# A change to a kernel

A Trainium2 kernel in raw Bass. Each change is traced through the code before it is run; then its result is given, and at the end why.

## The inputs

From the reference program:

~~~python
kernel_name = 'mk_gnn_preln_d4_gnn_r32_98f1df'
~~~

The reference program's inputs, by name, type and shape:

~~~text
x: float32 [50000, 64]
src: int32 [50000]
dst: int32 [50000]
edge_attr_64: float32 [50000, 64]
edge_weight: float32 [50000]
edge_weight1: float32 [50000, 1]
L0_gnn_W_f: float32 [192, 64]
L0_gnn_b_f: float32 [64]
L0_gnn_W_s: float32 [192, 64]
L0_gnn_b_s: float32 [64]
L1_gnn_W1: float32 [129, 64]
L1_gnn_b1: float32 [64]
L1_gnn_W2: float32 [64, 64]
L1_gnn_b2: float32 [64]
L2_gnn_W1l: float32 [64, 320]
L2_gnn_b1l: float32 [320]
L2_gnn_W1r: float32 [64, 320]
L2_gnn_b1r: float32 [320]
L2_gnn_att1: float32 [5, 64]
L2_gnn_bias1: float32 [64]
L2_gnn_W2l: float32 [64, 320]
L2_gnn_b2l: float32 [320]
L2_gnn_W2r: float32 [64, 320]
L2_gnn_b2r: float32 [320]
L2_gnn_att2: float32 [5, 64]
L2_gnn_bias2: float32 [64]
L2_gnn_Wfc: float32 [64, 64]
L2_gnn_bfc: float32 [64]
L3_gnn_W: float32 [64, 64]
L3_gnn_b: float32 [64]
L3_gnn_gamma: float32 [64]
L3_gnn_beta: float32 [64]
~~~

## The kernel

This version passes the check below. Parts that the changes do not touch are left out, as marked.

~~~python
from contextlib import ExitStack
import concourse.bass as bass
from concourse import mybir
F32 = mybir.dt.float32
BF16 = mybir.dt.bfloat16
I32 = mybir.dt.int32
ALU = mybir.AluOpType
ACT = mybir.ActivationFunctionType
AX = mybir.AxisListType
ds = bass.ds
P = 128
N = 50000
E = 50000
C = 64
H = 5
HC = H * C
TILES = 392
FULL = N // P
REST = N - FULL * P
BLK = 4
PAIRS = TILES // (2 * BLK)
# ... lines 22 to 24 left out
RINGS = 7
EXTRA = 200
RING = 4
CT = 98
# ... lines 29 to 37 left out
SLOPE = 0.2
BIG = 1.0e30
NQ = 5
STRIP = 32
# ... lines 42 to 48 left out
    def sem(self, name):
        self.sems.append(self.nc.alloc_semaphore(name))
        return self.sems[-1]
# ... lines 52 to 71 left out
        self.eng, self.sem, self.n = eng, sem, 0
# ... lines 73 to 76 left out
def build(nc, io, out):
    top = ExitStack()
    with top:
        def sb(name, shape, dt=F32, ctx=top):
            return ctx.enter_context(nc.sbuf_tensor(name, shape, dt))
# ... lines 82 to 86 left out
        hsT_d = dram("hsT_d", (2 * PAIRS, 2 * C, 2 * P))
# ... lines 88 to 97 left out
        src_i = sb("src_i", [P, TILES], I32)
        dst_i = sb("dst_i", [P, TILES], I32)
# ... lines 100 to 119 left out
        wcat = [sb(f"wcat{g}", [P, NQ, P]) for g in range(2)]
        bcat = [sb(f"bcat{g}", [P, 2, NQ]) for g in range(2)]
        acat = [sb(f"acat{g}", [P, NQ + 1, STRIP]) for g in range(2)]
# ... lines 123 to 152 left out
def setup(nc, io, S):
    acc, acc3, ident, ones, iota_n, iota_b = (S[k] for k in ("acc", "acc3", "ident", "ones", "iota_n", "iota_b"))
    dstf, rel, src_i, dst_i, gate = (S[k] for k in ("dstf", "rel", "src_i", "dst_i", "gate"))
    lo_i, extra_i, extra_n, extra_lo, eps, dst_d = (S[k] for k in ("lo_i", "extra_i", "extra_n", "extra_lo", "eps", "dst_d"))
    with Phase(nc) as ctx:
        def sb(name, shape, dt=F32):
            return ctx.enter_context(nc.sbuf_tensor(name, shape, dt))
        def sem(name):
            return ctx.sem((name))
# ... lines 162 to 166 left out
        lo, hi, more, upto, base = (sb(n, [1, TILES]) for n in ("lo", "hi", "more", "upto", "base"))
# ... lines 168 to 177 left out
        ends = ctx.enter_context(nc.psum_tensor("ends", [1, TILES], F32))
        lo_all = ctx.enter_context(nc.psum_tensor("lo_all", [P, TILES], F32))
        turned_col = ctx.enter_context(nc.psum_tensor("turned_col", [P, 2, 4], F32))
        counted = ctx.enter_context(nc.psum_tensor("counted", [P, 2, EXTRA], F32))
# ... lines 182 to 192 left out
        weights = []
# ... lines 194 to 196 left out
        for t, name in enumerate(("L0_gnn_W_f", "L0_gnn_W_s")):
            cols = slice(t * C, (t + 1) * C)
# ... lines 199 to 204 left out
        for half in range(2):
            at = slice(half * C, (half + 1) * C)
# ... lines 207 to 210 left out
        for g in range(2):
# ... lines 212 to 223 left out
            for s, side in enumerate("lr"):
                bias = w[f"L2_gnn_b{n}{side}"]
# ... lines 226 to 231 left out
            rows = att.rearrange("h (a c) -> a (h c)", a=1)
# ... lines 233 to 235 left out
            for to, h in enumerate((0, 1, 2, 3, 2, 3, 4, 4, 0, 1)):
                at = slice(3 * STRIP + to, 3 * STRIP + to + 1)
# ... lines 238 to 246 left out
        for half in range(2):
            at = slice(half * C, (half + 1) * C)
# ... lines 249 to 253 left out
        for half in range(2):
            at = slice(half * C, (half + 1) * C)
# ... lines 256 to 258 left out
        with nc.Block() as block:
# ... lines 260 to 299 left out
            def _(dve):
# ... lines 301 to 325 left out
                chain(nc.vector.tensor_copy(dst_i[:, :], clipped[:, :]))
# ... lines 327 to 333 left out
                chain(nc.vector.tensor_copy(hi_i[:, :], ends[:, :]))
# ... lines 335 to 371 left out
                dve.wait_ge(s_weights, 16 * len(weights))
# ... lines 373 to 388 left out
                for g in range(2):
                    low = S["wcat"][g][C:P]
                    chain(nc.vector.tensor_tensor(low[:, 3:5, :], low[:, 3:5, :], S["wl"][g][C:P, 0:2 * P].rearrange("p (q c) -> p q c", q=2), ALU.add))
                    chain(nc.vector.tensor_tensor(low[:, 2, C:P], low[:, 2, C:P], S["wl"][g][C:P, 2 * P:HC], ALU.add))
                    chain(nc.vector.tensor_tensor(S["bcat"][g][:, 0, :], S["bcat"][g][:, 0, :], S["bcat"][g][:, 1, :], ALU.add))
                    chain(nc.vector.tensor_scalar(S["bcat"][g][:, 0, :], S["bcat"][g][:, 0, :], 1.0 - SLOPE, None, ALU.mult))
                    chain(nc.vector.tensor_scalar(att_row[g][:, :], att_row[g][:, :], SLOPE, None, ALU.mult))
                    chain(nc.vector.tensor_tensor(att_row[g][:, :], att_row[g][:, :], S["wcat"][g][:, :, :].rearrange("p q c -> p (q c)"), ALU.mult))
                    heads = att_row[g][:, :].rearrange("p (h c) -> p h c", c=C)
                    for to, of in ((0, 0), (2, 8), (4, 2), (6, 4), (8, 6)):
                        chain(nc.vector.tensor_reduce(S["acat"][g][:, NQ, to:to + 2], heads[:, of:of + 2, :], AX.X, ALU.add))
# ... lines 400 to 402 left out
                    chain(nc.vector.tensor_scalar(S["lin_b"][g][:, :], S["lin_b"][g][:, :], SLOPE, None, ALU.mult))
            @block.tensor
            def _(pe):
# ... lines 406 to 413 left out
                nc.tensor.matmul(ends[:, :], ident[:, P - 1:P], clipped[:, :], start=True, stop=True).then_inc(s_ends, 1)
# ... lines 415 to 417 left out
                for c in range(4):
                    for n, row in enumerate((upto, hi)):
                        mm = nc.tensor.matmul(turned_col[0:CT, n, c:c + 1], row[0:1, c * CT:(c + 1) * CT], ones[0:1, 0:1], start=True, stop=True)
                mm.then_inc(s_ends, 1)
                pe.wait_ge(s_need, 4)
                for n, left in enumerate((None, wide_diff)):
                    for c in range(4):
                        mm = nc.tensor.matmul(counted[:, n, :], ones[0:CT, :] if left is None else left[:, c, :], passed[:, c, :],
                                              start=(c == 0), stop=(c == 3))
                mm.then_inc(s_ends, 1)
def node_pass(nc, S, layer):
    acc3, h_d, x_d, eps, deg_out = S["acc3"], S["h_d"], S["x_d"], S["eps"], S["deg_out"]
    groups = TILES // GRP
    with Phase(nc) as ctx:
        def sem(name):
            return ctx.sem((f"{name}{layer}"))
        def sb(name, shape):
            return [ctx.enter_context(nc.sbuf_tensor(f"{name}{layer}_{k}", shape, F32)) for k in range(2)]
# ... lines 436 to 447 left out
        with nc.Block() as block:
            @block.vector
            def _(dve):
# ... lines 451 to 455 left out
                def body(j, first):
                    for k in range(2):
                        x = acc3[:, ds((2 * j + k) * GRP, GRP), :]
                        nc.vector.tensor_reduce(mean[k][:, :], x, AX.X, ALU.add).then_inc(n_mean[k], 1)
                    for k in range(2):
                        x = acc3[:, ds((2 * j + k) * GRP, GRP), :]
# ... lines 462 to 475 left out
                    for k in range(2):
                        x = acc3[:, ds((2 * j + k) * GRP, GRP), :]
# ... lines 478 to 480 left out
                        if layer == 3:
# ... lines 482 to 485 left out
                            nc.vector.tensor_tensor(sq[k][:, :, :], h[k][:, :, :], bc(dsc[:, ds((2 * j + k) * GRP, GRP)]),
# ... lines 487 to 489 left out
            def _(act):
# ... lines 491 to 493 left out
                def body(j, first):
# ... lines 495 to 499 left out
                    for k in range(2):
# ... lines 501 to 503 left out
                        nc.scalar.activation(rstd[k][:, :], var[k][:, :], ACT.Sqrt, bias=eps[:, 0:1], scale=1.0 / C).then_inc(n_std[k], 1)
                    for k in range(2):
# ... lines 506 to 512 left out
                        nc.scalar.activation(h[k][:, :, :], xc[k][:, :, :], ACT.Relu).then_inc(n_h[k], 1)
                loop(act, groups // 2, body)
            @block.sync
            def _(sp):
                def body(j, first):
                    for k in range(2):
                        g = 2 * j + k
                        if layer == 3:
                            sp.wait_ge(n_add[k], j + 1)
                            sp.dma_start(x_rows[ds(g, 1)].rearrange("g p b c -> (g p) b c"), xs[k][:, :, :]).then_inc(n_out[k], 16)
                            sp.wait_ge(n_dg[k], j + 1)
                            sp.dma_start(h_rows[ds(g, 1)].rearrange("g p b c -> (g p) b c"), sq[k][:, :, :]).then_inc(n_out[k], 16)
                        else:
                            sp.wait_ge(n_h[k], j + 1)
                            sp.dma_start(h_rows[ds(g, 1)].rearrange("g p b c -> (g p) b c"), h[k][:, :, :]).then_inc(n_out[k], 16)
                            if layer == 2:
                                sp.dma_start(x_rows[ds(g, 1)].rearrange("g p b c -> (g p) b c"), acc3[:, ds(g * GRP, GRP), :]).then_inc(n_out[k], 16)
# ... lines 530 to 540 left out
class NodeSums:
    def __init__(self, nc, S, ctx, name, width, more=None):
        self.nc, self.S, self.width, self.more = nc, S, width, more
        self.sums_to = S["acc_h"] if width == C + H else S["acc3"]
        self.hots = [ctx.enter_context(nc.sbuf_tensor(f"hot_{name}_{k}", [P, BLK, WIN * P], F32)) for k in range(2)]
        self.parts = [ctx.enter_context(nc.psum_tensor(f"part_{name}_{k}", [P, 2, WIN, MOVED], F32)) for k in range(2)]
        self.apart, self.hot_ready, self.summed, self.added = (ctx.sem(f"{n}_{name}") for n in ("apart", "hot_ready", "summed", "added"))
    def hot(self, act, n, k):
        need(act, self.summed, BLK * (n - 1))
        for t in range(BLK):
            ins = self.nc.scalar.activation(self.hots[k][:, t, :], self.S["iota_n"][:, :], ACT.Abs, scale=-1.0,
                                            bias=self.S["rel"][:, ds(n * BLK + t, 1)])
        ins.then_inc(self.apart, 1)
        act.wait_ge(self.apart, n + 1)
        self.nc.scalar.activation(self.hots[k][:, :, :], self.hots[k][:, :, :], ACT.Relu, scale=-1.0, bias=1.0).then_inc(self.hot_ready, 1)
    def multiply(self, pe, n, k, m):
        need(pe, self.hot_ready, n + 1)
        for t in range(BLK):
            if t % 2 == 0:
                need(pe, self.added, BLK * (n - 1) + t + 2)
            for w in range(WIN):
                mm = self.nc.tensor.matmul(self.parts[t // 2][:, t % 2, w, :], self.hots[k][:, t, w * P:(w + 1) * P], m[:, t, :],
                                           start=True, stop=True)
            if t % 2:
                mm.then_inc(self.summed, 2)
    def windows(self, dve, n):
        return self.nc.values_load_multi_w_load_instructions(self.S["lo_i"][0:1, ds(n * BLK, BLK)], engines=(dve.engine,),
                                                             min_val=0, max_val=TILES - 1)[1]
    def add(self, dve, n, los):
        for t in range(BLK):
            if t % 2 == 0:
                dve.wait_ge(self.summed, BLK * n + t + 2)
            need(dve, self.added, BLK * n + t)
            part = self.parts[t // 2]
            x = self.sums_to[:, ds(los[t], WIN), :]
            ins = self.nc.vector.tensor_tensor(x, x, part[:, t % 2, :, 0:x.shape[2]], ALU.add)
            if self.more is not None:
# ... lines 578 to 591 stand in the diff
    m_rows = m_d.rearrange("(g b p) c -> g p b c", p=P, b=BLK)
    LAST_E = E - (NB - 1) * BLK * P
    with Phase(nc) as ctx:
        name = "e0"
        def sem(n):
            return ctx.sem(f"{n}_{name}")
        def ring(n, shape, count=RINGS):
            return [ctx.enter_context(nc.sbuf_tensor(f"{n}_{name}_{k}", shape, F32)) for k in range(count)]
        def ps(n, shape, count=2):
            return [ctx.enter_context(nc.psum_tensor(f"{n}_{name}_{k}", shape, F32)) for k in range(count)]
        z, att, m = ring("z", [P, BLK, 2 * C]), ring("att", [P, BLK, C]), ring("m", [P, BLK, MOVED])
        zT, aT = ring("zT", [P, BLK * P], 2), ring("aT", [P, 2 * P], 2)
        ef, sg, ab, ln = (ring(n, [P, BLK, C], 2) for n in ("ef", "sg", "ab", "ln"))
        zTp, aTp, pre = ps("zTp", [P, BLK * P], 1)[0], ps("aTp", [P, 2 * P], 1)[0], ps("pre", [P, 2, 4, 2 * C])
        sums = NodeSums(nc, S, ctx, name, C)
        gathered, att_in, m_out = ([sem(f"{n}_{k}_") for k in range(RINGS)] for n in ("gathered", "att_in", "m_out"))
        z_used, zT_ready, att_used, aT_ready, pre_ready, m_ready = (
            sem(n) for n in ("z_used", "zT_ready", "att_used", "aT_ready", "pre_ready", "m_ready"))
        f_step, s_step, sg_ready, soft_ready, s_blank = (sem(n) for n in ("f_step", "s_step", "sg_ready", "soft_ready", "s_blank"))
        def by_half(x):
            return x[:, :, :].rearrange("p (q h) c -> p h q c", h=2)
        with nc.Block() as block:
            @block.gpsimd
            def _(pool):
                gather_rows(nc, S, pool, h_d, (S["src_i"], S["dst_i"]), z, z_used, gathered)
            @block.sync
            def _(sp):
                def load(n, u):
                    k = u % RINGS
                    need(sp, att_used, n - RINGS + 1)
                    sp.dma_start(att[k][:, :, :], io["edge_attr_64"][ds(n * BLK * P, BLK * P), :].rearrange("(b p) c -> p b c", p=P)).then_inc(att_in[k], 32)
# ... lines 623 to 627 left out
                def store(n, u):
                    sp.wait_ge(m_ready, n + 1)
                    sp.dma_start(m_rows[ds(n, 1)].rearrange("g p b c -> (g p) b c")[:, :, 0:C], m[u % RINGS][:, :, 0:C]).then_inc(m_out[u % RINGS], 16)
# ... lines 631 to 647 left out
            def _(pe):
                def turn(n, u, i):
                    k = u % RINGS
                    pe.wait_ge(gathered[k], 32 * BLK * (2 * i + u // RINGS + 1))
# ... lines 652 to 654 left out
                    tr.then_inc(z_used, 1)
# ... lines 656 to 660 left out
                def project(n, u):
# ... lines 662 to 667 left out
                    for half in range(2):
                        nc.tensor.matmul(pre[k][:, half, 0:2, :].rearrange("p q c -> p (q c)"), S["ones3"][:, :], S["bias3"][:, :], start=True, stop=False,
                                         skip_group_check=True)
                    for t in range(BLK):
                        nc.tensor.matmul(pre[k][:, t % 2, t // 2, :], zT[k][:, t * P:(t + 1) * P], S["w0"][:, :], start=False, stop=False,
                                         skip_group_check=True)
                    for t in range(BLK):
                        rows, q = slice(t % 2 * C, (t % 2 + 1) * C), t // 2
                        mm = nc.tensor.matmul(pre[k][:, t % 2, q, :], aT[k][rows, q * P:(q + 1) * P], S["w0a"][rows, :], start=False, stop=True,
                                              skip_group_check=True)
                    mm.then_inc(pre_ready, 1)
# ... lines 679 to 690 left out
            def _(act):
                def copies(n, u):
                    k = u % 2
                    act.wait_ge(z_used, n + 1)
                    need(act, pre_ready, n - 1)
                    nc.scalar.copy(zT[k][:, :], zTp[:, :]).then_inc(zT_ready, 1)
                    act.wait_ge(att_used, n + 1)
                    nc.scalar.copy(aT[k][:, :], aTp[:, :]).then_inc(aT_ready, 1)
                def gates(n, u):
# ... lines 700 to 703 left out
                    nc.scalar.activation(by_half(ef[k]), pre[k][:, :, 0:2, 0:C], ACT.Exp, scale=-1.0).then_inc(f_step, 1)
                    act.wait_ge(s_step, 2 * n + 1)
                    nc.scalar.activation(ab[k][:, :, :], ab[k][:, :, :], ACT.Exp, scale=-1.0).then_inc(s_step, 1)
                    act.wait_ge(f_step, 2 * n + 1)
                    nc.scalar.activation(ef[k][:, :, :], ef[k][:, :, :], ACT.Ln, bias=1.0).then_inc(f_step, 1)
                    act.wait_ge(s_step, 2 * n + 2)
                    nc.scalar.activation(ln[k][:, :, :], ab[k][:, :, :], ACT.Ln, bias=1.0).then_inc(sg_ready, 1)
                    act.wait_ge(f_step, 2 * n + 2)
                    for t in range(BLK):
                        nc.scalar.activation(sg[k][:, t, :], ef[k][:, t, :], ACT.Exp, scale=-1.0,
                                             bias=S["gate"][:, ds(n * BLK + t, 1)]).then_inc(sg_ready, 1)
# ... lines 715 to 724 left out
            def _(dve):
# ... lines 726 to 729 left out
                def message(n, u):
                    k = u % 2
                    dve.wait_ge(sg_ready, (BLK + 1) * n + 1)
                    for half in range(2):
                        part = by_half(ln[k])[:, half]
                        nc.vector.scalar_tensor_tensor(out=part, in0=pre[k][:, half, 0:2, C:2 * C], scalar=0.0, in1=part,
# ... lines 736 to 753 left out
def plain_edges(nc, io, S):
# ... lines 755 to 758 left out
    with Phase(nc) as ctx:
        name = "e1"
        def sem(n):
            return ctx.sem(f"{n}_{name}")
        def ring(n, shape, count=RINGS, dt=F32):
            return [ctx.enter_context(nc.sbuf_tensor(f"{n}_{name}_{k}", shape, dt)) for k in range(count)]
        def one(n, shape, dt=F32):
            return ring(n, shape, 1, dt)[0]
        def ps(n, shape, count=2):
            return [ctx.enter_context(nc.psum_tensor(f"{n}_{name}_{k}", shape, F32)) for k in range(count)]
        z, m, aux = ring("z", [P, BLK, 2 * C]), ring("m", [P, BLK, MOVED]), ring("aux", [2, 2 * P])
        zT, uT = ring("zT", [P, BLK * P], 2), ring("uT", [P, 2 * P], 2)
        zTp, uTp, mp, count = ps("zTp", [P, BLK * P]), ps("uTp", [P, 2 * P]), ps("mp", [P, BLK, C], 1)[0], ps("count", [P, TILES], 1)[0]
        sums = NodeSums(nc, S, ctx, name, WIDTH, S["deg_in"])
# ... lines 773 to 775 left out
        gathered, aux_in, m_out = ([sem(f"{n}_{k}_") for k in range(RINGS)] for n in ("gathered", "aux_in", "m_out"))
        z_used, zT_ready, u_ready, uT_ready, mp_ready, m_ready, lo_hi, counted = (
            sem(n) for n in ("z_used", "zT_ready", "u_ready", "uT_ready", "mp_ready", "m_ready", "lo_hi", "counted"))
        s_blank, s_pre, s_zero = sem("s_blank"), sem("s_pre"), sem("s_zero")
        with nc.Block() as block:
            @block.gpsimd
            def _(pool):
                gather_rows(nc, S, pool, h_d, (S["src_i"], S["dst_i"]), z, z_used, gathered)
            @block.sync
            def _(sp):
                ew = io["edge_weight1"].rearrange("n a -> a n")
                def load(n, u):
                    k = u % RINGS
                    need(sp, u_ready, n - RINGS + 1)
                    sp.dma_start(aux[k][:, :], io["edge_weight1"][ds(n * BLK * P, BLK * P), :].rearrange("(h e) a -> h (e a)", h=2)).then_inc(aux_in[k], 32)
# ... lines 791 to 795 left out
                def store(n, u):
                    sp.wait_ge(m_ready, n + 1)
                    sp.dma_start(m_rows[ds(n, 1)].rearrange("g p b c -> (g p) b c")[:, :, 0:WIDTH], m[u % RINGS][:, :, 0:WIDTH]).then_inc(m_out[u % RINGS], 16)
# ... lines 799 to 815 left out
            def _(pe):
                def turn(n, u, i):
                    k = u % RINGS
                    pe.wait_ge(gathered[k], 32 * BLK * (2 * i + u // RINGS + 1))
# ... lines 820 to 822 left out
                    tr.then_inc(z_used, 1)
                def second(n, u):
                    pe.wait_ge(uT_ready, n + 1)
                    need(pe, m_ready, n)
                    for q in range(2):
                        mm = nc.tensor.matmul(mp[:, :, :].rearrange("p (h q) c -> p q h c", h=2)[:, q], uT[u % 2][:, q * P:(q + 1) * P], S["w1b"][:, :],
                                              start=True, stop=True)
                    mm.then_inc(mp_ready, 1)
                def degrees(n, u):
                    pe.wait_ge(lo_hi, n + 1)
                    for t in range(BLK):
                        mm = nc.tensor.matmul(count[:, :], hot_lo[u % 2][:, t, :], hot_hi[u % 2][:, t, :],
                                              start=(isinstance(n, int) and n == 0 and t == 0), stop=False, skip_group_check=True)
                    mm.then_inc(counted, 1)
# ... lines 837 to 839 left out
                def first_layer(n, u, i):
# ... lines 841 to 845 left out
                    for half in range(2):
                        mm = nc.tensor.matmul(uTp[u % 2][half * C:(half + 1) * C, :], S["w1"][:, :], zT[u % 2][:, half * 2 * P:(half + 1) * 2 * P],
                                              start=False, stop=True, skip_group_check=True)
                    mm.then_inc(u_ready, 1)
# ... lines 850 to 866 left out
            def _(act):
                def body(n, u, i):
                    k = u % 2
                    act.wait_ge(z_used, n + 1)
                    need(act, u_ready, n - 1)
                    nc.scalar.copy(zT[k][:, :], zTp[k][:, :]).then_inc(zT_ready, 1)
# ... lines 873 to 876 left out
                    nc.scalar.activation(uT[k][:, :], uTp[k][:, :], ACT.Relu, bias=S["b1"][:, 0:1]).then_inc(uT_ready, 1)
# ... lines 878 to 880 left out
            def _(dve):
# ... lines 882 to 888 left out
                nc.vector.tensor_single_scalar(lo[:, :], S["src_i"][:, :], P - 1, ALU.bitwise_and).then_inc(s_pre, 1)
                nc.vector.tensor_single_scalar(hi[:, :], S["src_i"][:, :], 7, ALU.logical_shift_right).then_inc(s_pre, 1)
# ... lines 891 to 895 left out
                def digits(n, u):
                    need(dve, counted, n - 1)
                    for t in range(BLK):
                        at = ds(n * BLK + t, 1)
                        nc.vector.tensor_scalar(hot_lo[u % 2][:, t, :], S["iota_n"][:, 0:P], lof[:, at], None, ALU.is_equal)
                        ins = nc.vector.tensor_scalar(hot_hi[u % 2][:, t, :], S["iota_b"][:, :], hif[:, at], None, ALU.is_equal)
# ... lines 902 to 920 left out
def copied_edges(nc, S):
    m_rows = S["m_d"].rearrange("(g b p) c -> g p b c", p=P, b=BLK)
    with Phase(nc) as ctx:
        name = "e3"
        z = [ctx.enter_context(nc.sbuf_tensor(f"z_{name}_{k}", [P, BLK, MOVED], F32)) for k in range(RINGS)]
        sums = NodeSums(nc, S, ctx, name, C)
        gathered, stored = ([ctx.sem(f"{n}_{name}_{k}") for k in range(RINGS)] for n in ("gathered", "stored"))
        s_clear = ctx.sem(f"s_clear_{name}")
        with nc.Block() as block:
            @block.gpsimd
            def _(pool):
                for n in range(NB):
# ... lines 933 to 936 left out
                    for t in range(BLK):
                        nc.gpsimd.indirect_dma_start(
                            out=z[k][:, t, 0:C], out_offset=None, in_=S["h_d"][:, :],
                            in_offset=bass.IndirectOffsetOnAxis(ap=S["src_i"][:, n * BLK + t:n * BLK + t + 1], axis=0)).then_inc(gathered[k], 16)
            @block.sync
            def _(sp):
                def body(n, u, i):
                    k = u % RINGS
                    sp.wait_ge(gathered[k], 16 * BLK * (2 * i + u // RINGS + 1))
                    sp.dma_start(m_rows[ds(n, 1)].rearrange("g p b c -> (g p) b c")[:, :, 0:C], z[k][:, :, 0:C]).then_inc(stored[k], 16)
# ... lines 947 to 950 left out
            def _(pe):
                pe.wait_ge(s_clear, 1)
                def body(n, u, i):
                    pe.wait_ge(gathered[u % RINGS], 16 * BLK * (2 * i + u // RINGS + 1))
# ... lines 955 to 970 left out
def extra_pass(nc, S, which):
    m_d = S["m_d"]
    sums_to = S["acc_h"] if which in (2, 3) else S["acc3"]
    more = S["deg_in"] if which == 1 else None
    width = {0: C, 1: C + 1, 2: C + H, 3: C + H, 4: C}[which]
    with Phase(nc) as ctx:
        name = f"r{which}"
        m = [ctx.enter_context(nc.sbuf_tensor(f"m_{name}_{k}", [P, width], F32)) for k in range(RING)]
        at = [ctx.enter_context(nc.sbuf_tensor(f"at_{name}_{k}", [P, 1], F32)) for k in range(RING)]
        hot = [ctx.enter_context(nc.sbuf_tensor(f"hot_{name}_{k}", [P, WIN * P], F32)) for k in range(RING)]
        part = [ctx.enter_context(nc.psum_tensor(f"part_{name}_{k}", [P, WIN, width], F32)) for k in range(RING)]
# ... lines 982 to 988 left out
        def load(eng, row, i):
            return nc.values_load_multi_w_load_instructions(S["extra_i"][0:1, row, ds(i * RING - RING, RING)], engines=(eng.engine,),
                                                            min_val=0, max_val=TILES - 1)[1]
        with nc.Block() as block:
            @block.sync
            def _(sp):
                for k in range(RING):
                    sp.sem_inc(summed[k], 1)
                def body(i):
                    a = load(sp, 0, i)
                    for k in range(RING):
                        sp.wait_ge(summed[k], i)
                        sp.dma_start(m[k][:, :], m_rows[ds(a[k], 1), :, 0:width].rearrange("a p c -> (a p) c")).then_inc(m_in[k], 16)
                all_turns(sp, body)
            @block.tensor
            def _(pe):
                def body(i):
                    for k in range(RING):
# ... lines 1007 to 1009 left out
                        for w in range(WIN):
                            mm = nc.tensor.matmul(part[k][:, w, :], hot[k][:, w * P:(w + 1) * P], m[k][:, :], start=True, stop=True)
                        mm.then_inc(summed[k], 1)
                all_turns(pe, body)
            @block.vector
            def _(dve):
                for k in range(RING):
                    dve.sem_inc(added[k], 1)
                def body(i):
                    a, b = load(dve, 0, i), load(dve, 1, i)
                    for k in range(RING):
                        nc.vector.tensor_tensor(at[k][:, :], S["dstf"][:, ds(a[k], 1)], S["extra_lo"][:, ds(i * RING - RING + k, 1)],
                                                ALU.subtract).then_inc(at_ready[k], 1)
                    for k in range(RING):
                        dve.wait_ge(at_ready[k], i)
                        nc.vector.tensor_scalar(hot[k][:, :], S["iota_n"][:, :], at[k][:, 0:1], None, ALU.is_equal).then_inc(hot_ready[k], 1)
                    for k in range(RING):
                        dve.wait_ge(summed[k], i + 1)
                        if k > 0:
                            dve.wait_ge(added[k - 1], i + 1)
                        x = sums_to[:, ds(b[k], WIN), :]
                        ins = nc.vector.tensor_tensor(x, x, part[k][:, :, 0:x.shape[2]], ALU.add)
                        if more is not None:
                            y = more[:, ds(b[k], WIN), :]
                            ins = nc.vector.tensor_tensor(y, y, part[k][:, :, C:width], ALU.add)
                        ins.then_inc(added[k], 1)
                    dve.wait_ge(added[RING - 1], i + 1)
                all_turns(dve, body)
def attention_logits(nc, S, g):
    table = S["h_d"] if g == 0 else S["g_d"]
    ident, wcat, bcat, acat, lin_b = (S["ident"], *(S[n][g] for n in ("wcat", "bcat", "acat", "lin_b")))
    with Phase(nc) as ctx:
        name = f"l{g}"
        def sems(n, count=2):
            return [ctx.sem((f"{n}_{name}_{k}")) for k in range(count)]
        def sb(n, shape, count=2):
            return [ctx.enter_context(nc.sbuf_tensor(f"{n}_{name}_{k}", shape, F32)) for k in range(count)]
        z, zT, logit = sb("z", [P, BLK, P], RINGS), sb("zT", [P, BLK * P]), sb("logit", [P, BLK * P])
        leak = sb("leak", [P, NQ, BLK * P])
        zTp = [ctx.enter_context(nc.psum_tensor(f"zTp_{name}_{k}", [P, BLK * P], F32)) for k in range(2)]
        tp = [ctx.enter_context(nc.psum_tensor(f"tp_{name}_{q}", [P, BLK * P], F32)) for q in range(NQ)]
        alp = ctx.enter_context(nc.psum_tensor(f"alp_{name}", [P, BLK * P], F32))
# ... lines 1052 to 1068 stand in the diff
                        sp.dma_start(S["al_d"][at:at + rows, ds(n * BLK * P, BLK * P)],
                                     logit[k][strip * STRIP:strip * STRIP + rows, :]).then_inc(al_out[k], 16)
                def body(n, u, i):
# ... lines 1072 to 1077 stand in the diff
                    sp.wait_ge(hs_out[k], 32 * (NB // 2))
                    sp.wait_ge(al_out[k], 64 * (NB // 2))
# ... lines 1080 to 1091 stand in the diff
                    need(pe, zT_ready, n - 1)
                    for t in range(BLK):
                        tr = nc.tensor.transpose(zTp[u % 2][:, t * P:(t + 1) * P], z[u % RINGS][:, t, :], ident[:, :])
# ... lines 1095 to 1118 stand in the diff
                def take_logits(n, k, turns):
                    dve.wait_ge(alp_ready, n + 1)
                    need(dve, al_out[k], 64 * turns)
                    nc.vector.tensor_scalar(logit[k][:, :], alp[:, :], lin_b[:, 0:1], None, ALU.add).then_inc(logit_ready, 1)
                def body(n, u, i):
                    k = u % 2
                    dve.wait_ge(z_used, n + 1)
                    need(dve, alp_ready, n - 1)
                    need(dve, hs_out[k], 32 * (UN // 2 * i + u // 2))
                    nc.vector.tensor_copy(zT[k][:, :], zTp[k][:, :]).then_inc(zT_ready, 1)
                    if has(n, 1):
                        take_logits(n - 1, 1 - k, UN // 2 * i + (u - 1) // 2)
                blocks(dve, body)
                take_logits(NB - 1, 1, NB // 2 - 1)
def softmax_stats(nc, S, g):
    acc, al, als, ident, ones, dst_d = S["acc"], S["al"], S["als"], S["ident"], S["ones"], S["dst_d"]
    R, W, T, G = SP_ROWS, SCAN_W, SCAN_T, SCAN_G
    with Phase(nc) as ctx:
        name = f"s{g}"
        views = [acc[0:R, k * W:(k + 1) * W] for k in range(12)]
        lg, ls, prev, nxt, fwd, bwd, pen_f, pen_b, mx, own, tot, gap = views
        dst_own, dst_prev, dst_next = own.bitcast(I32), prev.bitcast(I32), nxt.bitcast(I32)
        def sb(n, shape):
            return ctx.enter_context(nc.sbuf_tensor(f"{n}_{name}", shape, F32))
        flag = sb("flag", [R, 2])
        carry = sb("carry", [R, 2])
        row = sb("row", [1, 4, R])
        pt = [ctx.enter_context(nc.psum_tensor(f"pt_{name}_{k}", [P, 4, P], F32)) for k in range(4)]
        prow = ctx.enter_context(nc.psum_tensor(f"prow_{name}", [1, 4, P], F32))
        pcol = ctx.enter_context(nc.psum_tensor(f"pcol_{name}", [P, 2], F32))
# ... lines 1149 to 1153 left out
        with nc.Block() as block:
            @block.sync
            def _(sp):
# ... lines 1157 to 1159 left out
                for part, (e, x) in enumerate(((lg, ls), (mx, pen_f))):
                    for to, h, at in ((e, 0, 0), (e, 2, 4), (e, 4, 6), (x, 0, 8), (x, 2, 2), (x, 4, 7)):
                        count = 1 if h == 4 else 2
                        sp.dma_start(to[h * T:(h + count) * T, :],
                                     S["al_d"][part * 2 * H + at:part * 2 * H + at + count, :].rearrange("h (t e) -> (h t) e", e=W)).then_inc(s_in, 16)
            @block.tensor
            def _(pe):
                for turn in range(2):
# ... lines 1168 to 1173 left out
                    for n in range(2):
                        mm = nc.tensor.matmul(pcol[0:R, n:n + 1], row[0:1, n, :], ones[0:1, 0:1], start=True, stop=True)
                    mm.then_inc(s_q, 1)
# ... lines 1177 to 1191 left out
            def _(dve):
# ... lines 1193 to 1204 left out
                def both_ways(data, gain_f, gain_b, op0, op1, start, turn):
                    rev = slice(None, None, -1)
# ... lines 1207 to 1215 left out
                    ends = row[0:1, 0:4, :].rearrange("a n (h t) -> a n h t", t=T)
                    chain(nc.vector.memset(ends[:, 2, :, 0:1], start))
                    chain(nc.vector.memset(ends[:, 3, :, T - 1:T], start))
# ... lines 1219 to 1223 left out
                    chain(nc.vector.memset(ends[:, 0, :, 0:1], start))
                    chain(nc.vector.memset(ends[:, 1, :, T - 1:T], start))
# ... lines 1226 to 1254 left out
def attention_messages(nc, S, g):
# ... lines 1256 to 1259 left out
    with Phase(nc) as ctx:
        name = f"m{g}"
        def sem(n):
            return ctx.sem(f"{n}_{name}")
        def ring(n, shape, count=RINGS):
            return [ctx.enter_context(nc.sbuf_tensor(f"{n}_{name}_{k}", shape, F32)) for k in range(count)]
        hs, m = ring("hs", [P, 2 * P]), ring("m", [P, BLK, MOVED])
        prod, half_sum = ring("prod", [P, BLK, HC], 2), ring("half_sum", [P, BLK, 2, C], 2)
        xl = [ctx.enter_context(nc.psum_tensor(f"xl_{name}_{t}", [P, 2, 512], F32)) for t in range(3)]
        sums = NodeSums(nc, S, ctx, name, C + H)
# ... lines 1270 to 1274 left out
        with nc.Block() as block:
            @block.sync
            def _(sp):
                def load(n, u):
                    need(sp, xl_ready, 2 * (n - RINGS + 1))
                    sp.dma_start(hs[u % RINGS][:, :], S["hsT_d"][ds(n, 1)].rearrange("g c e -> (g c) e")).then_inc(hs_in[u % RINGS], 16)
                def store(n, u):
                    sp.wait_ge(m_ready, n + 1)
                    sp.wait_ge(als_in, n + 1)
                    sp.dma_start(m_rows[ds(n, 1), :, :, 0:C + H].rearrange("g p b c -> (g p) b c"), m[u % RINGS][:, :, 0:C + H]).then_inc(m_out[u % RINGS], 16)
# ... lines 1285 to 1294 left out
            def _(pe):
                def project(n, u):
                    for q in range(2):
                        need(pe, weighted, 2 * n if q else 2 * n - 3)
                        for half in range(2):
                            rows = slice(half * C, (half + 1) * C)
                            mm = nc.tensor.matmul(xl[slot(u, q)][:, half, 0:HC], hs[u % RINGS][rows, q * P:(q + 1) * P], wl[rows, :], start=True, stop=True)
                        mm.then_inc(xl_ready, 1)
# ... lines 1303 to 1317 left out
            def _(act):
                def body(n, u, i):
# ... lines 1320 to 1322 left out
                    nc.scalar.copy(m[u % RINGS][:, :, C:C + H], als[:, ds(n * BLK, BLK), :]).then_inc(als_in, 1)
                blocks(act, body)
            @block.vector
            def _(dve):
                nc.vector.memset(S["acc"][:, 0:HALF], 0.0).then_inc(s_clear, 1)
                dve.wait_ge(s_clear, 2)
                def weigh(n, u):
# ... lines 1330 to 1332 left out
                    for q in range(2):
                        dve.wait_ge(xl_ready, 2 * n + q + 1)
                        nc.vector.tensor_tensor(heads[:, 2 * q:2 * q + 2], xl[slot(u, q)][:, :, 0:HC].rearrange("p t (h c) -> p t h c", h=H),
                                                wide(al[:, ds(n * BLK + 2 * q, 2), :], 3, C), ALU.mult).then_inc(weighted, 1)
# ... lines 1337 to 1362 left out
def attention_nodes(nc, S, g):
    acc3, acc_h, deg_in, ident = S["acc3"], S["acc_h"], S["deg_in"], S["ident"]
    table = S["h_d"] if g == 0 else S["g_d"]
    rows_in = table.rearrange("(g b p) c -> g p b c", p=P, b=BLK)
# ... lines 1367 to 1369 left out
    with Phase(nc) as ctx:
# ... lines 1371 to 1373 left out
        def sem(n):
            return ctx.sem(f"{n}_{name}")
        def sb(n, shape, count=2):
            return [ctx.enter_context(nc.sbuf_tensor(f"{n}_{name}_{k}", shape, F32)) for k in range(count)]
# ... lines 1378 to 1381 left out
        xl = [ctx.enter_context(nc.psum_tensor(f"xl_{name}_{t}", [P, 2, 512], F32)) for t in range(2)]
        gTp = ctx.enter_context(nc.psum_tensor(f"gTp_{name}", [P, 2 * P], F32))
        fcp = ctx.enter_context(nc.psum_tensor(f"fcp_{name}", [P, BLK, C], F32))
# ... lines 1385 to 1392 left out
        with nc.Block() as block:
# ... lines 1394 to 1414 left out
            def _(pe):
# ... lines 1416 to 1421 left out
                def project(n, k):
                    pe.wait_ge(hT_ready, n + 1)
                    for q in range(2):
                        need(pe, weighted, 2 * n + q - 1)
                        for half in range(2):
                            rows = slice(half * C, (half + 1) * C)
                            mm = nc.tensor.matmul(xl[q][:, half, 0:HC], hT[k][rows, q * P:(q + 1) * P], wl[rows, :], start=True, stop=True)
# ... lines 1429 to 1435 left out
                def last_layer(n, k):
                    pe.wait_ge(gT_ready, n + 1)
                    need(pe, x_done, n)
                    for q in range(2):
                        mm = nc.tensor.matmul(fcp[:, 2 * q:2 * q + 2, :].rearrange("p t c -> p (t c)"), gT[k][:, q * P:(q + 1) * P], wfc[:, :],
# ... lines 1441 to 1495 left out
            def _(dve):
# ... lines 1497 to 1500 left out
                def add_up(n, k):
# ... lines 1502 to 1512 left out
                    here = rest[k][:, :, :] if g == 0 else acc_h[:, ds(tiles, BLK), 0:C]
# ... lines 1514 to 1534 left out
def finish(nc, S, out):
# ... lines 1536 to 1542 left out
    with Phase(nc) as ctx:
# ... lines 1544 to 1546 left out
        def sem(n):
            return ctx.sem((f"{n}_{name}"))
        def sb(n, shape, count=2):
            return [ctx.enter_context(nc.sbuf_tensor(f"{n}_{name}_{k}", shape, F32)) for k in range(count)]
        def one(n, shape):
            return ctx.enter_context(nc.sbuf_tensor(f"{n}_{name}", shape, F32))
        din, fold = one("din", [P, TILES]), one("fold", [P, P])
        sums, squares = one("sums", [P, NB]), one("squares", [P, NB])
        col = one("col", [P, 8])
        total, mean, neg_mean, std, scale, shift, neg_scale, neg_shift = (col[:, i:i + 1] for i in range(8))
# ... lines 1557 to 1734 left out
~~~

## The check

Each version is built for the chip and then run in the instruction-level simulator with its race detector on. The run must end, and the outputs must be finite and agree with the reference within bounds. A version can fail by a data race, a semaphore race, a deadlock, NaN or inf, wrong values, a read of memory that it has not written, or a refusal by the build. The simulator fills memory that was never written with NaN and refuses most reads of bytes that still belong to an earlier tile.

## Change 1, to the kernel above

~~~diff
--- before.py
+++ after.py
@@ -578,14 +578,15 @@
                 y = self.more[:, ds(los[t], WIN), :]
                 ins = self.nc.vector.tensor_tensor(y, y, part[:, t % 2, :, C:self.width], ALU.add)
             ins.then_inc(self.added, 1)
-def gather_rows(nc, S, pool, table, ends, z, z_used, gathered, per_use=1):
+def gather_rows(nc, S, pool, table, ends, z, z_used, gathered, per_use=1, swapped=BLK):
     for n in range(NB):
         if n >= RINGS:
             pool.wait_ge(z_used, per_use * (n - RINGS + 1))
         for t in range(BLK):
             for side, idx in enumerate(ends):
+                at = side if t < swapped else 1 - side
                 nc.gpsimd.indirect_dma_start(
-                    out=z[n % RINGS][:, t, side * C:(side + 1) * C], out_offset=None, in_=table[:, :],
+                    out=z[n % RINGS][:, t, at * C:(at + 1) * C], out_offset=None, in_=table[:, :],
                     in_offset=bass.IndirectOffsetOnAxis(ap=idx[:, n * BLK + t:n * BLK + t + 1], axis=0)).then_inc(gathered[n % RINGS], 16)
 def gated_edges(nc, io, S):
     h_d, m_d, ident = S["h_d"], S["m_d"], S["ident"]
@@ -1052,17 +1053,20 @@
         gathered, hs_out, al_out = sems("gathered", RINGS), sems("hs_out"), sems("al_out")
         z_used, zT_ready, t_ready, leak_ready, alp_ready, logit_ready = (
             ctx.sem(f"{n}_{name}") for n in ("z_used", "zT_ready", "t_ready", "leak_ready", "alp_ready", "logit_ready"))
+        wswap, aswap = sb("wswap", [P, NQ, P], 1)[0], sb("aswap", [P, STRIP], 1)[0]
+        weights, sides = (wcat, wswap), (slice(0, 2 * P), slice(2 * P, 4 * P))
+        swapped = ctx.sem(f"swapped_{name}")
         with nc.Block() as block:
             @block.gpsimd
             def _(pool):
-                gather_rows(nc, S, pool, table, (S["src_i"], S["dst_i"]), z, z_used, gathered)
+                gather_rows(nc, S, pool, table, (S["src_i"], S["dst_i"]), z, z_used, gathered, swapped=BLK // 2)
             @block.sync
             def _(sp):
                 def store_rows(n, k):
                     sp.wait_ge(zT_ready, n + 1)
-                    for half in range(2):
-                        sp.dma_start(S["hsT_d"][ds(n, 1), half * C:(half + 1) * C, :].rearrange("g c (p e) -> (g c) p e", e=P),
-                                     zT[k][0:C, :].rearrange("c (p h e) -> c h p e", h=2, e=P)[:, half]).then_inc(hs_out[k], 16)
+                    for p in range(2):
+                        sp.dma_start(S["hsT_d"][ds(n, 1), :, p * P:(p + 1) * P].rearrange("g (h c) e -> (g c) h e", h=2),
+                                     zT[k][p * C:(p + 1) * C, p * 2 * P:(p + 1) * 2 * P].rearrange("c (h e) -> c h e", e=P)).then_inc(hs_out[k], 16)
                 def store_logits(n, k):
                     sp.wait_ge(logit_ready, n + 1)
                     for strip, at, rows in STRIP_ROWS:
@@ -1072,6 +1076,10 @@
                     store_rows(n, u % 2)
                     if has(n, 1):
                         store_logits(n - 1, (u + 1) % 2)
+                for half in range(2):
+                    here, there = slice(half * C, (half + 1) * C), slice((1 - half) * C, (2 - half) * C)
+                    sp.dma_start(wswap[here, :, :], wcat[there, :, :]).then_inc(swapped, 16)
+                    sp.dma_start(aswap[here, :], acat[there, NQ, :]).then_inc(swapped, 16)
                 blocks(sp, body)
                 store_logits(NB - 1, 1)
                 for k in range(2):
@@ -1080,12 +1088,15 @@
             @block.tensor
             def _(pe):
                 def contract(n, k):
-                    pe.wait_ge(leak_ready, NQ * (n + 1))
+                    pe.wait_ge(leak_ready, (NQ + 2) * (n + 1))
                     need(pe, logit_ready, n)
                     for q in STRIP_ORDER:
                         at = STRIP_OF[q] * STRIP
-                        mm = nc.tensor.matmul(alp[at:at + STRIP, :], acat[:, q, :], zT[k][:, :] if q == NQ else leak[k][:, q, :],
-                                              start=(q in (0, 1, 2, NQ)), stop=(q not in (0, 2)))
+                        if q == NQ:
+                            for cols, left in zip(sides, (acat[:, NQ, :], aswap[:, :])):
+                                nc.tensor.matmul(alp[at:at + STRIP, cols], left, zT[k][:, cols], start=True, stop=True)
+                        else:
+                            mm = nc.tensor.matmul(alp[at:at + STRIP, :], acat[:, q, :], leak[k][:, q, :], start=(q in (0, 1, 2)), stop=(q not in (0, 2)))
                     mm.then_inc(alp_ready, 1)
                 def turn(n, u, i):
                     pe.wait_ge(gathered[u % RINGS], 32 * BLK * (2 * i + u // RINGS + 1))
@@ -1095,24 +1106,37 @@
                     tr.then_inc(z_used, 1)
                 def project(n, k):
                     pe.wait_ge(zT_ready, n + 1)
-                    for q in range(NQ):
-                        rows = slice(0, P) if q < 3 else slice(C, P)
-                        nc.tensor.matmul(tp[q][:, :], wcat[rows, q, :], zT[k][rows, :], start=True, stop=True).then_inc(t_ready, 1)
+                    for q in range(3):
+                        for left, cols in zip(weights, sides):
+                            mm = nc.tensor.matmul(tp[q][:, cols], left[:, q, :], zT[k][:, cols], start=True, stop=True)
+                        mm.then_inc(t_ready, 1)
+                    for q in range(2):
+                        for p in range(2):
+                            rows = slice((1 - p) * C, (2 - p) * C)
+                            mm = nc.tensor.matmul(tp[3 + p][:, sides[q]], weights[p][rows, 3 + q, :], zT[k][rows, sides[p]], start=True, stop=True)
+                            if q == 1:
+                                mm.then_inc(t_ready, 1)
                 def body(n, u, i):
                     turn(n, u, i)
                     if has(n, 1):
                         contract(n - 1, (u + 1) % 2)
                     project(n, u % 2)
+                pe.wait_ge(swapped, 64)
                 blocks(pe, body)
                 contract(NB - 1, 1)
             @block.scalar
             def _(act):
                 def body(n, u, i):
                     need(act, alp_ready, n - 1)
-                    for q in range(NQ):
+                    for q in range(3):
                         act.wait_ge(t_ready, NQ * n + q + 1)
                         nc.scalar.activation(leak[u % 2][:, q, :], tp[q][:, :], ACT.Relu, bias=bcat[:, 0, q:q + 1],
                                              scale=1.0 - SLOPE).then_inc(leak_ready, 1)
+                    for p in range(2):
+                        act.wait_ge(t_ready, NQ * n + 4 + p)
+                        for q in range(2):
+                            nc.scalar.activation(leak[u % 2][:, 3 + q, sides[p]], tp[3 + p][:, sides[q]], ACT.Relu, bias=bcat[:, 0, 3 + q:4 + q],
+                                                 scale=1.0 - SLOPE).then_inc(leak_ready, 1)
                 blocks(act, body)
             @block.vector
             def _(dve):
~~~

### Trace

1. Diff, hunk by hunk.
- `gather_rows`: new `swapped=BLK`. The destination column half of `z` becomes `at`, flipped for t >= swapped. Semaphore `gathered` is unchanged.
- `attention_logits` buffers: `wswap` [128,5,128], `aswap` [128,32], tuples `weights` and `sides` (columns 0:256 and 256:512), semaphore `swapped`.
- Pool calls with `swapped=2`.
- `store_rows`: two DMAs by p, reading `zT[k]` at partitions p*64 and columns p*256 into `hsT_d`.
- SP: four setup DMAs, each +16 on `swapped`.
- `contract`: waits on 7*(n+1) and splits the NQ matmul into two column halves. `mm` is set only in the else branch.
- `project`: q 0..2 in two column halves; q 3,4 in four K=64 matmuls into `tp[3+p]`. PE waits `swapped` 64.
- ACT: three full activations and four half ones.

2. Gather layout. For t=0,1, `at = side`: source features land in z columns 0:64 and destination features in 64:128. For t=2,3, `1 - side` puts destination in 0:64 and source in 64:128. Each t still fills both halves, eight DMAs of 16 = 128 = `32 * BLK`, which is the PE wait for i=0, u=0. At u=7 the slot is 0 and the wait is 256. The other visible callers use the default 4, so `t < swapped` always holds and they are unchanged.

3. After transpose, `zT` columns 0:256 hold [src; dst] by partition, and columns 256:512 hold [dst; src]. Does `store_rows` still write source features? The old code put tile t=2p+h at hsT rows h*64+c, columns p*128+e. New p=0 reads partitions 0:64, columns h*128+e, so source of t=h. New p=1 reads partitions 64:128, columns 256+h*128+e, so source of t=2+h. The destination `"g (h c) e -> (g c) h e"` on columns p*128.. gives row h*64+c. Shapes are [64,2,128] on both sides. Is merging (g c) legal when the g stride is 32768 and c spans 64*256=16384? g has size 1, and only one index exists there, so no address depends on its stride. The old slice had the same size-1 g with those same two numbers. The two DMAs write disjoint columns and add 32 per block, matching `32 * (UN // 2 * i + u // 2)` and the final `32 * (NB // 2)`.

4. Swapped weights. `wswap[here] <- wcat[there]` for both halves, all five q; `aswap` likewise from `acat[..., NQ, :]`. Are all source bytes written? Setup reads all of `wcat[g][:, :, :]` in the product with `att_row`, and the previous `contract` read all of `acat[:, NQ, :]`. All of this was written in the setup phase. Partition crossing is done by DMA, which takes partitions from dim 0 on each side. Four DMAs give 64, and `pe.wait_ge(swapped, 64)` precedes `blocks(pe, body)`. With one semaphore shared by four DMAs, only the full total is waited on, so no partial count can satisfy it. Only PE reads `wswap` and `aswap`.

5. `project`, q 0..2: columns 0:256 use `wcat`, columns 256:512 use `wswap`, whose rows 0:64 are the destination weights facing destination features. Correct. Both matmuls have start=True in one bank. The second clears bits, not data, and nothing accumulates there. The increment rides on the second; the Trainium skill's TensorE text states that matmuls complete in program order, so the first half is finished too.

6. `project`, q 3,4: p=0 uses `wcat[64:128]` and `zT[64:128, 0:256]` (destination); p=1 uses `wswap[0:64]` and `zT[0:64, 256:512]` (destination). Both operands share partitions. Do the two row tiles hit one bank? PSUM notes in the Trainium skill say different row tiles must not write one bank at once. Row tile 64 writes only `tp[3]` and row tile 0 only `tp[4]`; each is 2 KiB, its own bank. No conflict.

7. ACT side. `tp[3+p][:, sides[q]]` holds head block 3+q for side p, and ACT writes it to `leak[:, 3+q, sides[p]]` with bias column 3+q. Correct mapping. t_ready for block 0: 1,2,3, then p=0,q=1 gives 4, then p=1,q=1 gives 5. ACT waits 1,2,3,4,5. At 4, both halves of `tp[3]` are complete, and of the `tp` banks PE can be writing only `tp[4]`. Block 1 waits 6,7,8,9,10. At n=97 the last is 490 = 5*98.

8. Reuse. leak_ready gets 3+4=7 per block. `contract(0)` waits 7 and runs before `project(1)`, so all reads of `tp` of block 0 are finished. `contract(97)` waits 686 = 7*98. Leak slot reuse at n=2 waits alp_ready 1, meaning contract(0) is complete, provided step 9 holds.

9. Does alp_ready cover every alp write? `mm` is now the last matmul with q != NQ. If NQ stood last in `STRIP_ORDER`, the increment would fire before the two NQ matmuls, and DVE could read the alp bank while PE writes it. `STRIP_ORDER` is defined in lines left out. Printed flags show that q 3 and 4 close groups opened by 0 and 2, so they follow those; the place of NQ relative to them is not shown. No printed line proves the fault, and none excludes it.

10. Do the split NQ matmuls disturb other groups? The row table in setup puts the linear part at `3 * STRIP`. q0 with q4, q1, and q2 with q3 fill the other three strips, judging by the start/stop flags and row order. Each strip is one 32-partition quadrant. `first_mm` clears the bank only in the written quadrant, so open groups in other strips keep their bits. Inside strip 3 the second half's start clears the first half's bits, but nothing accumulates afterwards. For columns 256:512, `aswap` on [dst; src] gives the same sum as before.

11. zT reuse by DVE: need alp_ready n-1 covers the contract reads of block n-2, and hs_out covers the stores. New partitions 64:128 in the store are covered by the same wait.

12. Space: wswap adds 2560 bytes and aswap 128 per partition, in a phase with visible rings of about 43 KB, so growth is small. PSUM stays 2+5+1 = 8 banks. One more semaphore is added.

13. Weighing. Data mapping, counts 5 and 7, row tiles and DMA totals all agree. The riskiest new access is DVE's read of `alp` after an increment carried by the last non-NQ matmul; its order rests on the unprinted `STRIP_ORDER`. Among printed accesses, the row-tiled writes are the riskiest, closed by `tp[3 + p]`. The forecast is a pass, with a data race as the residual risk.

Verdict before the run: it passes the check (chance of passing: 84 in 100).

### Result

The version passed the check. It also gave the right result on a Trainium2 chip.

## Why change 1 passed

A near version failed with a data race:

~~~text
PsumBankConflict: PSUM bank conflict (core 0): PE WRITE(tp_l0_3) and the earlier PE WRITE(tp_l0_3) both use PSUM bank 5, partitions 0-31, and nothing orders them: the earlier instruction is PE instruction #4500 and engine PE is only synchronized with PE instructions through #4493. PSUM collision: two Tensor Engine matmuls from different row tiles (stationary operands at SBUF partitions 64 and 0, tiling mode 64x128) write the same PSUM bank quadrant (partitions 0-127 and 0-127) without ordering. The PE array runs different row tiles of one tiling mode concurrently; on trn2 this is NRT error 1004 (PSUM_COLLISION) at 4 or more fp32 columns per matmul and silently wrong sums at 1-2 columns.
[cut]
~~~

From that version to this one:

~~~diff
--- before.py
+++ after.py
@@ -1089,5 +1089,5 @@
             def _(pe):
                 def contract(n, k):
-                    pe.wait_ge(leak_ready, NQ * (n + 1))
+                    pe.wait_ge(leak_ready, (NQ + 2) * (n + 1))
                     need(pe, logit_ready, n)
                     for q in STRIP_ORDER:
@@ -1111,9 +1111,10 @@
                             mm = nc.tensor.matmul(tp[q][:, cols], left[:, q, :], zT[k][:, cols], start=True, stop=True)
                         mm.then_inc(t_ready, 1)
-                    for q, p in ((3, 0), (4, 1), (3, 1), (4, 0)):
-                        rows = slice((1 - p) * C, (2 - p) * C)
-                        mm = nc.tensor.matmul(tp[q][:, sides[p]], weights[p][rows, q, :], zT[k][rows, sides[p]], start=True, stop=True)
-                        if p == 4 - q:
-                            mm.then_inc(t_ready, 1)
+                    for q in range(2):
+                        for p in range(2):
+                            rows = slice((1 - p) * C, (2 - p) * C)
+                            mm = nc.tensor.matmul(tp[3 + p][:, sides[q]], weights[p][rows, 3 + q, :], zT[k][rows, sides[p]], start=True, stop=True)
+                            if q == 1:
+                                mm.then_inc(t_ready, 1)
                 def body(n, u, i):
                     turn(n, u, i)
@@ -1128,8 +1129,13 @@
                 def body(n, u, i):
                     need(act, alp_ready, n - 1)
-                    for q in range(NQ):
+                    for q in range(3):
                         act.wait_ge(t_ready, NQ * n + q + 1)
                         nc.scalar.activation(leak[u % 2][:, q, :], tp[q][:, :], ACT.Relu, bias=bcat[:, 0, q:q + 1],
                                              scale=1.0 - SLOPE).then_inc(leak_ready, 1)
+                    for p in range(2):
+                        act.wait_ge(t_ready, NQ * n + 4 + p)
+                        for q in range(2):
+                            nc.scalar.activation(leak[u % 2][:, 3 + q, sides[p]], tp[3 + p][:, sides[q]], ACT.Relu, bias=bcat[:, 0, 3 + q:4 + q],
+                                                 scale=1.0 - SLOPE).then_inc(leak_ready, 1)
                 blocks(act, body)
             @block.vector
~~~

The easiest place to break is the pair of K=64 projections. For p=0 the stationary rows are `slice((1 - p) * C, (2 - p) * C)` = 64:128; for p=1 they are 0:64. These are two row tiles, and nothing in `project` waits between them. The PSUM page states the deciding rule: different row tiles must not access one bank at the same time. The message applies it.

The near version chose the bank by head block. Its order `((3, 0), (4, 1), (3, 1), (4, 0))` put row tile 64 and then row tile 0 into `tp[3]`, and row tile 0 and then 64 into `tp[4]`. The message names that pair: two writes of `tp_l0_3` in bank 5, stationary operands at partitions 64 and 0. Writing different columns did not help, because both writes cover the same bank and quadrants.

This version writes `tp[3 + p][:, sides[q]]`. Row tile 64 only ever reaches `tp[3]` and row tile 0 only `tp[4]`, each a full 2 KiB bank.

The other lines follow from that. ACT reads `tp[3 + p][:, sides[q]]` into `leak[u % 2][:, 3 + q, sides[p]]`, so the logits keep their layout. It makes 3 + 4 = 7 increments per block, which `(NQ + 2) * (n + 1)` matches. `t_ready` still rises by 5 per block, the last two at `q == 1`.

The trace in hindsight. The forecast was right. Step 6 decided it: it asked whether the two row tiles share a bank and closed it with `tp[3 + p]`, the very point on which the near version failed. Steps 7 and 8 recount correctly: waits 4 and 5 for block 0, 490 = 5*98, 686 = 7*98. Step 9 left open where NQ stands in `STRIP_ORDER`, a left-out line; the pass reports no race on `alp` in the simulator, though the order itself remains unprinted. Step 10's pairing "q0 with q4, q1, and q2 with q3" was inferred from the printed start/stop flags and row order, since the strip tables are left out; the right values support the strips being usable, not that exact pairing.

To carry over. When a matmul is cut into matmuls of one tiling mode whose stationary operands start at different partitions, list the PSUM bank and quadrants each row tile writes and check that no bank quadrant receives two row tiles without ordering, even at disjoint columns. Then recount the consumer's increments against the wait.
